# A change to a kernel

A Trainium2 kernel in Tile for eight cores. Each change is traced through the code before it is run; then its result is given, and at the end why.

## The inputs

From the reference program:

~~~python
kernel_name = 'mk_sandwich_d1_jaxref_r8_531cce'
~~~

The reference program's inputs, by name, type and shape, before any split over the cores:

~~~text
L0_attn_x: bfloat16 [4, 1024, 128]
L0_attn_wq: bfloat16 [128, 32]
L0_attn_bq: bfloat16 [32]
L0_attn_wqc: bfloat16 [32, 0]
L0_attn_bqc: bfloat16 [0]
L0_attn_wqr: bfloat16 [128, 128]
L0_attn_bqr: bfloat16 [128]
L0_attn_wkv: bfloat16 [128, 32]
L0_attn_bkv: bfloat16 [32]
L0_attn_wkr: bfloat16 [128, 128]
L0_attn_bkr: bfloat16 [128]
L0_attn_wkc: bfloat16 [32, 0]
L0_attn_bkc: bfloat16 [0]
L0_attn_wv: bfloat16 [32, 128]
L0_attn_bv: bfloat16 [128]
L0_attn_wo: bfloat16 [128, 128]
L0_attn_bo: bfloat16 [128]
L0_ffn_ln_scale: bfloat16 [128]
L0_ffn_ln_bias: bfloat16 [128]
L0_ffn_gate_w: bfloat16 [8, 128]
L0_ffn_Wg: bfloat16 [8, 128, 256]
L0_ffn_Wu: bfloat16 [8, 128, 256]
L0_ffn_Wd: bfloat16 [8, 256, 128]
L0_ffn_sWg: bfloat16 [128, 256]
L0_ffn_sWu: bfloat16 [128, 256]
L0_ffn_sWd: bfloat16 [256, 128]
~~~

## The kernel

This version passes the check below.

~~~python
import math
import numpy as np
import ml_dtypes
import concourse.bass as bass
import concourse.tile as tile
from concourse import mybir
F32 = mybir.dt.float32
BF16 = mybir.dt.bfloat16
ACT = mybir.ActivationFunctionType
ALU = mybir.AluOpType
NE = 8
SCALE = 1.0 / math.sqrt(8.0)
def input_shard_spec():
    return {"L0_attn_x": (("core_a", "core_b"), None, None)}
def _tables():
    inv = 1.0 / 10000.0 ** (np.arange(0, 128, 2, dtype=np.float32) / 128)
    ang = np.arange(1024, dtype=np.float32)[:, None] * inv[None, :]
    emb = np.concatenate([ang, ang], axis=-1)
    cos = np.cos(emb).T.astype(np.float32)
    sin = np.sin(emb).T.astype(np.float32)
    sin[:64] *= -1.0
    cs = np.stack([cos, sin], axis=1)
    own = cs.reshape(128, 2, 4, 2, 2, 64)
    csk = cs.reshape(128, 2, 4, 256)
    csm = np.stack([np.concatenate([csk, own[:, :, :, :, h, :].reshape(128, 2, 4, 128)], axis=3).transpose(0, 2, 1, 3)
                    for h in range(2)])
    i = np.arange(128)[:, None] % 64
    k = np.arange(128)[None, :]
    ml = np.stack([np.where((k - 64 * h >= 1) & (np.minimum(k - 64 * h - 1, 63) == i), -30000.0, 0.0) for h in range(2)])
    mr = (i >= np.arange(64)[None, :]).astype(np.float32)
    dm = np.concatenate([ml, np.stack([mr, mr])], axis=2)
    bf = ml_dtypes.bfloat16
    return csm.astype(bf), dm.astype(bf)
def kernel(tc, ins, outs):
    nc = tc.nc
    out = outs[0]
    g = {k: ins["L0_" + k] for k in (
        "attn_x", "attn_wqr", "attn_bqr", "attn_wkv", "attn_bkv", "attn_wkr", "attn_bkr",
        "attn_wv", "attn_bv", "attn_wo", "attn_bo", "ffn_ln_scale", "ffn_ln_bias",
        "ffn_gate_w", "ffn_Wg", "ffn_Wu", "ffn_Wd", "ffn_sWg", "ffn_sWu", "ffn_sWd")}
    x = g["attn_x"]
    csm_np, dm_np = _tables()
    csm_d = nc.inline_tensor(csm_np, name="csm_tab")
    dm_d = nc.inline_tensor(dm_np, name="dm_tab")
    idb_d = nc.inline_tensor(np.eye(128).astype(ml_dtypes.bfloat16), name="idb_tab")
    idf_d = nc.inline_tensor(np.eye(128).astype(np.float32), name="idf_tab")
    pm = np.zeros((128, 8), np.float32)
    for p in range(128):
        pm[p, (p // 8) % 8] = 1.0
    pm_d = nc.inline_tensor(np.repeat(pm[:, :, None], 128, axis=2).astype(ml_dtypes.bfloat16), name="pm_tab")
    half = nc.sync.partition_id() % 2
    half_pe = nc.tensor.partition_id() % 2
    from contextlib import ExitStack
    with ExitStack() as es:
        cst = es.enter_context(tc.sbuf_pool(name="cst", bufs=1))
        wrk = es.enter_context(tc.sbuf_pool(name="wrk", bufs=2))
        hpool = es.enter_context(tc.sbuf_pool(name="hp", bufs=4))
        ppool = es.enter_context(tc.sbuf_pool(name="pp", bufs=8))
        big = es.enter_context(tc.psum_pool(name="big", bufs=2))
        accp = es.enter_context(tc.psum_pool(name="accp", bufs=1))
        gup = es.enter_context(tc.psum_pool(name="gup", bufs=2))
        sml = es.enter_context(tc.psum_pool(name="sml", bufs=1))
        def T(shape, dt, name):
            return cst.tile(shape, dt, name=name)
        xk = T([128, 8, 128], BF16, "xk")
        xr = x[0].rearrange("(j p) e -> p j e", p=128)
        idb = T([128, 128], BF16, "idb")
        wk = T([128, 192], BF16, "wk")
        wq = T([128, 192], BF16, "wq")
        csm = T([128, 4, 2, 384], BF16, "csm")
        brow = T([128, 4, 192], BF16, "brow")
        oneb = T([128, 256], BF16, "oneb")
        rowb = T([10, 128], BF16, "rowb")
        wkv = T([128, 128], BF16, "wkv")
        wv = T([128, 128], BF16, "wv")
        xo = T([128, 4, 128], BF16, "xo")
        dm = T([128, 192], BF16, "dm")
        pmk = T([128, 8, 128], BF16, "pmk")
        idf = T([128, 128], F32, "idf")
        wob = T([128, 128], BF16, "wob")
        bo1 = T([1, 128], BF16, "bo1")
        vz = T([128, 8, 4, 160], BF16, "vz")
        epsc = T([128, 1], F32, "epsc")
        dum = T([128, 1], F32, "dum")
        EN = mybir.EngineType
        ends = {}
        def later(inst, eng):
            tc.add_manual_dep(inst.ins, ends[eng].ins.name, NOSYNC, reason="after the head")
            return inst
        NOSYNC = mybir.DependencyInfo(mybir.DependencyClass.NoSync, mybir.DependencyReason.DATA)
        with tc.manual_schedule(engines={EN.DVE, EN.PE, EN.Activation, EN.Pool}):
            nc.vector.memset(epsc[:], 1e-5)
            nc.vector.memset(oneb[:], 1.0)
            nc.gpsimd.memset(brow[:].bitcast(F32), 0.0)
            nc.gpsimd.memset(wkv[:], 0.0)
            nc.gpsimd.memset(wv[:], 0.0)
            dps = sml.tile([128, 512], F32, name="dps", tag="sml")
            nc.tensor.matmul(dps[:, 0:128], lhsT=oneb[:, 0:128], rhs=oneb[:].rearrange("p (a w) -> p a w", a=2)[:, bass.ds(half_pe, 1), :], start=True, stop=True)
            for n in range(22):
                nc.tensor.matmul(dps[:, 0:256], lhsT=oneb[:, 0:128], rhs=oneb[:], start=True, stop=True)
            for j in range(8):
                nc.vector.memset(vz[:, j].bitcast(F32), 0.0)
            mhalf = T([128, 8], F32, "mhalf")
            nc.gpsimd.memset(mhalf[:], -0.5)
            nc.sync.dma_start(out=xk[:, 0:2, :], in_=xr[:, 0:2, :])
            nc.scalar.activation(dum[:], epsc[:], ACT.Gelu)
            nc.sync.dma_start(out=xk[:, 2:4, :], in_=xr[:, 2:4, :])
            nc.sync.dma_start(out=wk[:, 0:128], in_=g["attn_wkr"][:, :])
            nc.gpsimd.dma_start(out=brow[0:1, 0, 0:128], in_=g["attn_bkr"][:].unsqueeze(0))
            nc.gpsimd.dma_start(out=brow[0:1, 1, 0:128], in_=g["attn_bqr"][:].unsqueeze(0))
            nc.sync.dma_start(out=wq[:, 0:128], in_=g["attn_wqr"][:, :])
            nc.scalar.dma_start(out=xk[:, 4:8, :], in_=xr[:, 4:8, :])
            nc.scalar.dma_start(out=idb[:], in_=idb_d[:, :])
            nc.gpsimd.dma_start(out=brow[0:1, 2, 0:32], in_=g["attn_bkv"][:].unsqueeze(0))
            nc.gpsimd.dma_start(out=brow[0:1, 3, 0:128], in_=g["attn_bv"][:].unsqueeze(0))
            nc.sync.dma_start(out=csm[:, 0], in_=csm_d[bass.ds(half, 1), :, 0].squeeze(0))
            nc.scalar.dma_start(out=wkv[:, 0:32], in_=g["attn_wkv"][:, :])
            nc.sync.dma_start(out=csm[:, 1], in_=csm_d[bass.ds(half, 1), :, 1].squeeze(0))
            nc.sync.dma_start(out=wv[0:32, :], in_=g["attn_wv"][:, :])
            nc.sync.dma_start(out=pmk[:], in_=pm_d[:, :, :])
            nc.sync.dma_start(out=csm[:, 2:4], in_=csm_d[bass.ds(half, 1), :, 2:4].squeeze(0))
            nc.sync.dma_start(out=dm[:], in_=dm_d[bass.ds(half, 1), :, :].squeeze(0))
            nc.sync.dma_start(out=wob[:], in_=g["attn_wo"][:, :])
            nc.sync.dma_start(out=bo1[:], in_=g["attn_bo"][:].unsqueeze(0))
            nc.sync.dma_start(out=rowb[0:8, :], in_=g["ffn_gate_w"][:, :])
            nc.sync.dma_start(out=rowb[8:9, :], in_=g["ffn_ln_scale"][:].unsqueeze(0))
            nc.sync.dma_start(out=rowb[9:10, :], in_=g["ffn_ln_bias"][:].unsqueeze(0))
            xov = x[0].rearrange("(c a h r) e -> h a r c e", a=2, h=2, r=64)
            for a in range(2):
                nc.sync.dma_start(out=xo[64 * a:64 * a + 64, :, :], in_=xov[bass.ds(half, 1), a].squeeze(0))
            nc.sync.dma_start(out=idf[:], in_=idf_d[:, :])
            WG = T([128, 9, 256], BF16, "WG")
            WU = T([128, 9, 256], BF16, "WU")
            WD = T([128, 9, 2, 128], BF16, "WD")
            nc.sync.dma_start(out=WG[:, 8, :], in_=g["ffn_sWg"][:, :])
            nc.sync.dma_start(out=WU[:, 8, :], in_=g["ffn_sWu"][:, :])
            nc.sync.dma_start(out=WD[:, 8], in_=g["ffn_sWd"][:, :].rearrange("(i p) d -> p i d", p=128))
            nc.sync.dma_start(out=WG[:, 0:8, :], in_=g["ffn_Wg"].rearrange("n e i -> e n i"))
            nc.sync.dma_start(out=WU[:, 0:8, :], in_=g["ffn_Wu"].rearrange("n e i -> e n i"))
            for i in range(2):
                nc.sync.dma_start(out=WD[:, 0:8, i, :], in_=g["ffn_Wd"][:, 128 * i:128 * i + 128, :].rearrange("n p d -> p n d"))
            st = T([128, 8, 6], F32, "st")
            mv = T([128, 8, 2], F32, "mv")
            rs = T([128, 8], F32, "rs")
            sd = T([128, 8], F32, "sd")
            xn = T([128, 8, 128], BF16, "xn")
            xnT = T([128, 8, 128], BF16, "xnT")
            xnv = xnT[:].rearrange("p j (h r) -> p j h r", h=2)
            kq = T([128, 4, 384], BF16, "kq")
            qz = T([128, 8, 512], BF16, "qz")
            ckv = T([128, 1024], BF16, "ckv")
            gelus = []
            slow = [False]
            kqm = T([128, 3, 384], BF16, "kqm")
            kqx = T([128, 3], F32, "kqx")
            hb = T([128, 16], BF16, "hb")
            gflag = T([1, 1], mybir.dt.int32, "gflag")
            def bound():
                later(nc.vector.tensor_tensor(kqm[:, 0:2], kq[:, 0:2, :], kq[:, 2:4, :], ALU.max), "DVE")
                nc.vector.tensor_tensor(kqm[:, 2], kqm[:, 0], kqm[:, 1], ALU.max)
                nc.vector.reduce_max(kqx[:], kqm[:, 2].rearrange("p (n w) -> p n w", w=128), axis=mybir.AxisListType.X)
                later(nc.gpsimd.memset(hb[:], 0.0), "Pool")
                for i in range(2):
                    later(nc.gpsimd.tensor_copy(hb[64 * i:64 * i + 64, 8 * i:8 * i + 8], pmk[64 * i:64 * i + 64, :, 0]), "Pool")
                nc.vector.tensor_scalar(kqx[:], kqx[:], 1.0e15, 0.25, ALU.min, ALU.max)
                nc.gpsimd.tensor_tensor(yb[0][:, 128:130], kqx[:, 0:2], kqx[:, 2:3].to_broadcast([128, 2]), ALU.mult)
            def verdict():
                bd = sml.tile([16, 16], F32, name="bd", tag="sml")
                nc.tensor.matmul(bd[:], lhsT=hb[:], rhs=ev[0][:, :, 128:130], start=True, stop=True)
                over = wrk.tile([16, 16], F32, name="over")
                cnt = wrk.tile([16, 1], F32, name="cnt")
                nc.vector.tensor_scalar(over[:], bd[:], 60.0 * math.sqrt(8.0), None, ALU.is_gt)
                nc.vector.reduce_sum(cnt[:], over[:], axis=mybir.AxisListType.X)
                tot = sml.tile([1, 1], F32, name="tot", tag="sml")
                nc.tensor.matmul(tot[:], lhsT=cnt[:], rhs=ones[0:16, 0:1], start=True, stop=True)
                nc.vector.tensor_copy(gflag[:], tot[:])
            def st_stats(s):
                for j in (2 * s, 2 * s + 1):
                    nc.vector.bn_stats(st[:, j, :], xk[:, j, :])
                for j in (2 * s, 2 * s + 1):
                    nc.vector.bn_aggr(mv[:, j, :], st[:, j, :])
                sl = slice(2 * s, 2 * s + 2)
                nc.vector.tensor_scalar(sd[:, sl], mv[:, sl, 1], 1e-5, None, ALU.add)
                ends["Pool"] = nc.gpsimd.tensor_tensor(rs[:, sl], sd[:, sl], mhalf[:, 0:2], ALU.pow)
            tps = {}
            def st_norm(s):
                sl = slice(2 * s, 2 * s + 2)
                tp = tps[s] = gup.tile([128, 2, 128], BF16, name="tp", tag="gu")
                for i in range(2):
                    j = 2 * s + i
                    nc.vector.tensor_scalar(xn[:, j, :], xk[:, j, :], mv[:, j, 0:1], rs[:, j:j + 1], ALU.subtract, ALU.mult)
                    nc.tensor.transpose(tp[:, i, :], xn[:, j, :], idb[:])
            Ms, vvs, ts = {}, {}, {}
            def st_xnT(s):
                nc.scalar.copy(xnT[:, 2 * s:2 * s + 2, :], tps[s][:])
            def st_mm(s):
                M = Ms[s] = big.tile([128, 2, 512], F32, name="M", tag="big")
                for i in (1, 0):
                    for (w_, n, c0, wd, rhs) in ((wk, 0, 0, 256, xnT[:, 2 * s:2 * s + 2, :]),
                                                 (wq, 1, 256, 128, xnv[:, 2 * s:2 * s + 2, bass.ds(half_pe, 1), :])):
                        o = M[:, i, c0:c0 + wd]
                        nc.tensor.matmul(o, lhsT=w_[:, 64 * i:64 * i + 128], rhs=rhs, start=True, stop=False)
                        nc.tensor.matmul(o, lhsT=brow[:, n, 64 * i:64 * i + 128], rhs=oneb[:, 0:wd], start=False, stop=True)
                for i in range(2):
                    nc.tensor.matmul(M[:, i, 384:512], lhsT=wkv[:], rhs=xnT[:, 2 * s + i, :], start=True, stop=False)
                    nc.tensor.matmul(M[:, i, 384:512], lhsT=brow[:, 2, 0:128], rhs=oneb[:, 0:128], start=False, stop=True)
            def st_bt(s):
                bt = wrk.tile([128, 384], BF16, name="bt")
                t1 = wrk.tile([128, 384], BF16, name="t1")
                t2 = wrk.tile([128, 384], BF16, name="t2")
                ts[s] = t1, t2
                nc.scalar.copy(bt[:], Ms[s][:, 1, 0:384])
                nc.gpsimd.tensor_tensor(t2[:], bt[:], csm[:, s, 1, :], ALU.mult)
            def st_t1(s):
                nc.vector.tensor_tensor(ts[s][0][:], Ms[s][:, 0, 0:384], csm[:, s, 0, :], ALU.mult)
            def st_add(s):
                nc.vector.tensor_add(ts[s][0][:], ts[s][0][:], ts[s][1][:])
            def st_kq(s):
                gelus.append(nc.scalar.activation(kq[:, s, :], ts[s][0][:], ACT.Gelu))
            def st_ckv(s):
                gelus.append(nc.scalar.activation(ckv[:, 256 * s:256 * s + 256].rearrange("p (i k) -> p i k", i=2), Ms[s][:, :, 384:512], ACT.Gelu))
            def st_qz(s):
                nc.vector.tensor_tensor(qz[:, :, 128 * s:128 * s + 128], kq[:, s, 256:384].unsqueeze(1).to_broadcast([128, 8, 128]), pmk[:], ALU.mult)
            def st_v(s):
                if s % 2 == 0:
                    pool_, tag_ = ((accp, "acc"), (sml, "sml"))[s // 2]
                    vvs[s] = pool_.tile([128, 2, 2, 128], F32, name="vv", tag=tag_)
                    vvs[s + 1] = vvs[s]
                for i in range(2):
                    j = 2 * s + i
                    ends["PE"] = nc.tensor.matmul(vvs[s][:, s % 2, i, :], lhsT=ckv[:, 128 * j:128 * j + 128], rhs=wv[:], start=True, stop=True)
            def st_vz(s):
                for i in range(2):
                    j = 2 * s + i
                    ends["DVE"] = nc.vector.tensor_copy(vz[:, j].rearrange("p r (m w) -> p r m w", w=40)[:, :, :, 0:8],
                                          vvs[s][:, s % 2, i, :].rearrange("p (r m d) -> p r m d", r=4, m=4))
            def fill(n):
                for _ in range(n):
                    nc.tensor.matmul(dps[:, 0:256], lhsT=oneb[:, 0:128], rhs=oneb[:], start=True, stop=True)
            st_stats(0)
            nc.gpsimd.tensor_copy(wk[:, 128:192], wk[:, 0:64])
            nc.gpsimd.tensor_copy(brow[0:1, 0:2, 128:192], brow[0:1, 0:2, 0:64])
            st_stats(1)
            nc.gpsimd.tensor_copy(wq[:, 128:192], wq[:, 0:64])
            st_stats(2)
            st_norm(0)
            st_xnT(0)
            fill(2)
            st_stats(3)
            st_norm(1)
            st_xnT(1)
            st_mm(0)
            st_norm(2)
            st_bt(0)
            st_xnT(2)
            st_mm(1)
            st_norm(3)
            st_t1(0)
            st_bt(1)
            st_xnT(3)
            st_ckv(0)
            st_add(0)
            st_t1(1)
            st_kq(0)
            st_mm(2)
            st_v(0)
            st_bt(2)
            st_add(1)
            st_qz(0)
            st_ckv(1)
            st_kq(1)
            st_t1(2)
            st_mm(3)
            st_v(1)
            st_bt(3)
            st_add(2)
            st_qz(1)
            st_ckv(2)
            st_kq(2)
            st_t1(3)
            st_vz(0)
            st_add(3)
            st_ckv(3)
            st_kq(3)
            st_qz(2)
            st_v(2)
            st_v(3)
            st_vz(1)
            st_qz(3)
            st_vz(2)
            st_vz(3)
        em = T([128, 4, 32], BF16, "em")
        ones = T([128, 128], F32, "ones")
        ebase = T([128, 8], F32, "ebase")
        mr8 = T([128, 4, 8], F32, "mr8")
        later(nc.gpsimd.memset(em[:], 0.0), "Pool")
        for m in range(4):
            later(nc.gpsimd.memset(em[:, m, 8 * m:8 * m + 8], 1.0), "Pool")
        later(nc.gpsimd.memset(ones[:], 1.0), "Pool")
        later(nc.gpsimd.memset(ebase[:], math.e), "Pool")
        later(nc.gpsimd.memset(mr8[:], 3.0e38), "Pool")
        wst = T([128, 6], F32, "wst")
        wmv = T([128, 2], F32, "wmv")
        wo32 = T([128, 128], F32, "wo32")
        bo32 = T([1, 128], F32, "bo32")
        colb = T([128, 10], F32, "colb")
        gws = T([128, 8], F32, "gws")
        gwl = T([128, 8], F32, "gwl")
        gcb = T([128, 8], F32, "gcb")
        bst = T([1, 6], F32, "bst")
        bob = T([128, 128], F32, "bob")
        bmv = T([1, 2], F32, "bmv")
        bvc = T([128, 1], F32, "bvc")
        def consts():
            later(nc.vector.bn_stats(wst[:], wob[:]), "DVE")
            nc.vector.bn_aggr(wmv[:], wst[:])
            nc.vector.tensor_scalar(wo32[:], wob[:], wmv[:, 0:1], None, ALU.subtract)
            later(nc.vector.bn_stats(bst[:], bo1[:]), "DVE")
            nc.vector.bn_aggr(bmv[:], bst[:])
            nc.vector.tensor_scalar(bo32[:], bo1[:], bmv[:, 0:1], None, ALU.subtract)
            cb_ps = sml.tile([128, 10], BF16, name="cb_ps", tag="sml")
            later(nc.tensor.transpose(cb_ps[:], rowb[:], idb[0:10, 0:10]), "PE")
            nc.vector.tensor_copy(colb[:], cb_ps[:])
            bc_ps = sml.tile([128, 1], F32, name="bc_ps", tag="sml")
            later(nc.tensor.matmul(bc_ps[:], lhsT=brow[:, 3, 0:128], rhs=oneb[:, 0:1], start=True, stop=True), "PE")
            nc.vector.tensor_copy(bvc[:], bc_ps[:])
            bw_ps = sml.tile([1, 128], F32, name="bw_ps", tag="sml")
            nc.tensor.matmul(bw_ps[:], lhsT=bvc[:], rhs=wo32[:], start=True, stop=True)
            nc.vector.tensor_add(bo32[:], bo32[:], bw_ps[:])
            bb_ps = sml.tile([128, 128], F32, name="bb_ps", tag="sml")
            nc.tensor.matmul(bb_ps[:], lhsT=ones[0:1, :], rhs=bo32[:], start=True, stop=True)
            nc.vector.tensor_copy(bob[:], bb_ps[:])
            nc.vector.tensor_scalar(gws[:], colb[:, 0:8], colb[:, 8:9], None, ALU.mult)
            nc.vector.tensor_scalar(gwl[:], colb[:, 0:8], colb[:, 9:10], None, ALU.mult)
            gc_ps = sml.tile([128, 8], F32, name="gc_ps", tag="sml")
            nc.tensor.matmul(gc_ps[:], lhsT=ones[:], rhs=gwl[:], start=True, stop=True)
            nc.vector.tensor_copy(gcb[:], gc_ps[:])
        yb = [T([128, 130 if c == 0 else 128], BF16, f"yb{c}") for c in range(4)]
        ev = [T([128, 8, 130 if c == 0 else 128], BF16, f"ev{c}") for c in range(4)]
        ysl = T([128, 4, 128], BF16, "ysl")
        evs = T([128, 8, 512], BF16, "evs")
        ccs = ExitStack()
        es.callback(ccs.close)
        cc = ccs.enter_context(tc.collective(replica_groups=[list(range(8))], shared_outs=[e_[:] for e_ in ev], sems=4))
        ov = out.rearrange("b (c a h r) e -> c a h r b e", a=2, h=2, r=64)
        def share(c):
            inc = cc.remote_dma_broadcast_einops(ev[c][:], yb[c][:], remote_sem=cc.sems[c], repeat="R p f -> S p R f")
            cc.wait_inc(cc.sems[c], inc, acquire=[ev[c][:]])
            if c < 3:
                stores(c, ev[c][:, :, 0:128])
        def stores(c, src):
            for a in range(2):
                for h in range(2):
                    eng = nc.scalar if c == 3 and a == 1 else nc.sync
                    eng.dma_start(out=ov[c, a, h], in_=src[64 * a:64 * a + 64].rearrange("r (b h) e -> r h b e", h=2)[:, h])
        def groups_of(c):
            per_m = [[(m, j, 2 * c if j <= 2 * c else 2 * c + 1, 128 if j <= 2 * c else 64) for j in range(2 * c + 2)] for m in range(4)]
            if c == 0:
                gs = [per_m[0] + per_m[1], per_m[2] + per_m[3]]
            elif c == 1:
                gs = per_m
            elif c == 2:
                gs = []
                for h in range(2):
                    gs += [per_m[2 * h][0:4], per_m[2 * h + 1][0:4], per_m[2 * h][4:6] + per_m[2 * h + 1][4:6]]
            else:
                gs = []
                for m in range(4):
                    gs += [per_m[m][0:4], per_m[m][4:8]]
            res = []
            for gr in gs:
                o, lst = 0, []
                for (m, j, q0, w) in gr:
                    lst.append((m, j, q0, w, o))
                    o += w
                res.append((lst, o))
            return res
        def emit_scores(c, lst, W):
            Ps = []
            for rp in range(2):
                S = big.tile([128, 2, 512], F32, name="S", tag="big")
                P = ppool.tile([128, 2, 512], BF16, name="P")
                for (m, j, q0, w, off) in lst:
                    for i in range(2):
                        pe(nc.tensor.matmul(S[:, i, off:off + w],
                                            lhsT=kq[64 * i:64 * i + 64, j // 2, 128 * (j % 2):128 * (j % 2) + 128],
                                            rhs=qz[64 * i:64 * i + 64, 4 * rp + m, 64 * q0:64 * q0 + w], start=True, stop=(j < 2 * c),
                                            skip_group_check=True))
                    if j >= 2 * c:
                        for i in range(2):
                            pe(nc.tensor.matmul(S[:, i, off:off + 64], lhsT=dm[64 * i:64 * i + 64, 0:128], rhs=dm[64 * i:64 * i + 64, 128:192],
                                                start=False, stop=True, skip_group_check=True))
                exps.append(nc.scalar.activation(P[:, :, 0:W], S[:, :, 0:W], ACT.Exp, scale=SCALE))
                ei = exps[-1]
                if c == 0:
                    for gi_ in gelus:
                        tc.add_manual_dep(ei.ins, gi_.ins.name, mybir.DependencyInfo(mybir.DependencyClass.NoSync, mybir.DependencyReason.DATA),
                                          reason="table order")
                Ps.append(P)
                yield Ps
        accs, started = {}, {}
        last_pe = [None]
        exps = []
        pe_order = [True]
        def pe(inst):
            if pe_order[0]:
                if last_pe[0] is not None:
                    tc.add_manual_dep(inst.ins, last_pe[0].ins.name, NOSYNC, reason="PE order")
                last_pe[0] = inst
            return inst
        def emit_av(c, lst, Ps, last):
            if c not in accs:
                accs[c] = accp.tile([128, 2, 128], F32, name="acc", tag="acc")
                started[c] = [False] * 4
            acc = accs[c]
            for idx, (m, j, q0, w, off) in enumerate(lst):
                c0 = 64 * (q0 - 2 * c)
                for t in range(2):
                    for r in range(4):
                        lw = vz[:, j, r, 32 * m:32 * m + 32] if t == 0 else em[:, m, :]
                        pe(nc.tensor.matmul(acc[32 * r:32 * r + 32, t, c0:128], lhsT=lw, rhs=Ps[r % 2][:, r // 2, off:off + w],
                                            start=not started[c][r], stop=(last and idx == len(lst) - 1 and t == 1),
                                            skip_group_check=True))
                        started[c][r] = True
        def ln_stats(src, name):
            s6 = wrk.tile([128, 6], F32, name=name + "s6")
            m2 = wrk.tile([128, 2], F32, name=name + "m2")
            v = wrk.tile([128, 1], F32, name=name + "v")
            r_ = wrk.tile([128, 1], F32, name=name + "r")
            nc.vector.bn_stats(s6[:], src)
            nc.vector.bn_aggr(m2[:], s6[:])
            nc.vector.tensor_scalar(v[:], m2[:, 1:2], 1e-5, None, ALU.add)
            nc.gpsimd.tensor_tensor(r_[:], v[:], mhalf[:, 0:1], ALU.pow)
            return m2, r_
        fs = {}
        work = []
        finals = []
        def front(c, src, f):
            m2, r_ = ln_stats(src, "a")
            yield
            x1 = f["x1"] = wrk.tile([128, 128], F32, name="x1")
            nc.vector.scalar_tensor_tensor(x1[:], in0=src, scalar=r_[:], in1=xo[:, c, :], op0=ALU.mult, op1=ALU.add)
            m1, r1 = ln_stats(x1[:], "b")
            yield
            xf = f["xf"] = wrk.tile([128, 128], F32, name="xf")
            (nc.gpsimd if c < 3 else nc.vector).tensor_scalar(xf[:], x1[:], m1[:, 0:1], r1[:], ALU.subtract, ALU.mult)
            rv = wrk.tile([128, 1], F32, name="rv")
            r2 = f["r2"] = wrk.tile([128, 1], F32, name="r2")
            nc.gpsimd.tensor_tensor(rv[:], r1[:], r1[:], ALU.mult)
            nc.gpsimd.tensor_tensor(rv[:], rv[:], m1[:, 1:2], ALU.mult)
            nc.gpsimd.tensor_scalar(rv[:], rv[:], 1.0, 1e-5, ALU.mult, ALU.add)
            nc.gpsimd.tensor_tensor(r2[:], rv[:], mhalf[:, 0:1], ALU.pow)
            yield
        def project(oT):
            a_ps = sml.tile([128, 128], F32, name="a_ps", tag="sml")
            pe(nc.tensor.matmul(a_ps[:], lhsT=oT[:], rhs=wo32[:], start=True, stop=True))
            a_sb = wrk.tile([128, 128], F32, name="a_sb")
            nc.vector.tensor_add(a_sb[:], a_ps[:], bob[:])
            return a_sb
        def logits(c, f):
            lg = f["lg"] = wrk.tile([128, 8], F32, name="lg")
            t8 = f["t8"] = wrk.tile([128, 8], F32, name="t8")
            lg_ps = f["lg_ps"]
            nc.vector.scalar_tensor_tensor(lg[:], in0=lg_ps[:], scalar=f["r2"][:], in1=gcb[:], op0=ALU.mult, op1=ALU.add)
            nc.vector.max(t8[:], lg[:])
        def select(c, f):
            nsel = f["nsel"] = wrk.tile([128, 8], F32, name="nsel")
            nc.vector.tensor_copy(mr8[:, c, 0:2], f["t8"][:, 0:2])
            nc.vector.match_replace(out=nsel[:], in_to_replace=mr8[:, c, :], in_values=f["lg"][:], imm_value=3.0e38)
        def weights(f, ex, z):
            w = f["w"] = wrk.tile([128, 8], F32, name="w")
            s2 = wrk.tile([128, 1], F32, name="s2")
            nc.vector.scalar_tensor_tensor(w[:], in0=f["nsel"][:], scalar=3.0e38, in1=ex[:], op0=ALU.is_equal, op1=ALU.mult)
            nc.vector.reduce_sum(s2[:], w[:], axis=mybir.AxisListType.X)
            nc.vector.scalar_tensor_tensor(s2[:], in0=z[:], scalar=1e-5, in1=s2[:], op0=ALU.mult, op1=ALU.add)
            nc.vector.reciprocal(s2[:], s2[:])
            nc.vector.tensor_scalar(w[:], w[:], s2[:], None, ALU.mult)
        def guarded():
            slow[0] = True
            del work[:], tq[:], hq[:], finals[:]
            neg = T([128, 256], F32, "neg")
            msk = T([128, 2, 128], mybir.dt.uint32, "msk")
            mps = gup.tile([128, 512], F32, name="mps", tag="gu")
            nc.vector.memset(neg[:], -1.0e37)
            nc.vector.memset(msk[0:64, 1, :], 1)
            nc.vector.memset(msk[64:128, 0, :], 0)
            for a in range(2):
                nc.tensor.matmul(mps[64 * a:64 * a + 64, 0:128], lhsT=dm[64 * a:64 * a + 64, 128:192], rhs=dm[64 * a:64 * a + 64, 0:128], start=True, stop=True)
                nc.vector.tensor_scalar(msk[64 * a:64 * a + 64, a, :], mps[64 * a:64 * a + 64, 0:128], -1.0, None, ALU.is_lt)
            for c in range(4):
                nk = 2 * c + 2
                op = sml.tile([128, 2, 128], F32, name="oa_s", tag="sml")
                for m in range(4):
                    for r in range(4):
                        i, m8 = r // 2, 4 * (r % 2) + m
                        S = big.tile([128, 1024], F32, name="S_s", tag="big")
                        for s in range(c + 1):
                            nc.tensor.matmul(S[:, 256 * s:256 * s + 256], lhsT=qz[64 * i:64 * i + 64, m8, 128 * c:128 * c + 128],
                                             rhs=kq[64 * i:64 * i + 64, s, 0:256], start=True, stop=True)
                        nc.vector.copy_predicated(S[:, 256 * c:256 * c + 256], msk[:].rearrange("p a k -> p (a k)"), neg[:])
                        mx = wrk.tile([128, 1], F32, name="mx_s")
                        nc.vector.reduce_max(mx[:], S[:, 0:128 * nk], axis=mybir.AxisListType.X)
                        nc.vector.tensor_scalar(mx[:], mx[:], -SCALE, None, ALU.mult)
                        Pq = wrk.tile([128, 1024], BF16, name="P_s")
                        nc.scalar.activation(Pq[:, 0:128 * nk], S[:, 0:128 * nk], ACT.Exp, scale=SCALE, bias=mx[:])
                        pt = gup.tile([128, 8, 128], BF16, name="pt_s", tag="gu")
                        for j in range(nk):
                            nc.tensor.transpose(pt[:, j, :], Pq[:, 128 * j:128 * j + 128], idb[:])
                        Pk = wrk.tile([128, 8, 128], BF16, name="Pk_s")
                        nc.scalar.copy(Pk[:, 0:nk], pt[:, 0:nk])
                        for t in range(2):
                            for j in range(nk):
                                lw = vz[:, j, r, 32 * m:32 * m + 32] if t == 0 else em[:, m, :]
                                nc.tensor.matmul(op[32 * r:32 * r + 32, t, :], lhsT=lw, rhs=Pk[:, j, :], start=(m == 0 and t == 0 and j == 0),
                                                 stop=(m == 3 and t == 1 and j == nk - 1), skip_group_check=True)
                oa = wrk.tile([128, 2, 128], F32, name="oa")
                nc.vector.tensor_copy(oa[:], op[:])
                for _ in chain(c, oa):
                    pass
                while work or tq or hq:
                    unit_experts()
                while finals:
                    step(finals)
            with tc.collective(replica_groups=[list(range(8))], shared_outs=[evs[:]], sems=1) as c2:
                inc = c2.remote_dma_broadcast_einops(evs[:], ysl[:].rearrange("p c e -> p (c e)"), remote_sem=c2.sems[0], repeat="R p f -> S p R f")
                c2.wait_inc(c2.sems[0], inc, acquire=[evs[:]])
            for c in range(3):
                stores(c, evs[:, :, 128 * c:128 * c + 128])
            nc.vector.tensor_copy(ev[3][:], evs[:, :, 384:512])
        def chain(c, oa):
            f = fs[c] = {}
            rden = wrk.tile([128, 128], F32, name="rden")
            oT = wrk.tile([128, 128], F32, name="oT")
            nc.vector.reciprocal(rden[:, 0:64], oa[:, 1, 0:64])
            yield
            yield
            nc.vector.reciprocal(rden[:, 64:128], oa[:, 1, 64:128])
            nc.gpsimd.tensor_mul(oT[:], oa[:, 0, :], rden[:])
            yield
            yield
            yield
            yield
            yield
            a_sb = project(oT)
            fr = front(c, a_sb[:], f)
            next(fr)
            yield
            yield
            next(fr)
            yield
            yield
            next(fr)
            yield
            yield
            yield
            yield
            yield
            yield
            xfp = sml.tile([128, 128], F32, name="xfp", tag="sml")
            pe(nc.tensor.transpose(xfp[:], f["xf"][:], idf[:]))
            xfT = wrk.tile([128, 128], F32, name="xfT")
            xfb = f["xfb"] = wrk.tile([128, 128], BF16, name="xfb")
            nc.vector.tensor_copy(xfT[:], xfp[:])
            nc.vector.tensor_copy(xfb[:], xfT[:])
            yield
            work.extend((c, e) for e in (8, 0, 1, 2, 3, 4, 5, 6, 7))
            f["fo"] = [wrk.tile([128, 128], F32, name=f"fo{n}") for n in range(2)]
            f["used"] = [False, False]
            yield
            lg_ps = f["lg_ps"] = sml.tile([128, 8], F32, name="lg_ps", tag="sml")
            pe(nc.tensor.matmul(lg_ps[:], lhsT=xfT[:], rhs=gws[:], start=True, stop=True))
            logits(c, f)
            nmx = wrk.tile([128, 1], F32, name="nmx")
            nc.vector.tensor_scalar(nmx[:], f["t8"][:, 0:1], -1.0, None, ALU.mult)
            select(c, f)
            yield
            ex = wrk.tile([128, 8], F32, name="ex")
            z = wrk.tile([128, 1], F32, name="z")
            nc.scalar.activation(ex[:], f["lg"][:], ACT.Exp, bias=nmx[:], accum_out=z[:])
            yield
            yield
            yield
            weights(f, ex, z)
            yield
        def add_y(f, n, e, y):
            fo, used = f["fo"][n], f["used"]
            if e == 8:
                nc.vector.tensor_copy(fo[:], y)
            elif not used[n]:
                nc.vector.tensor_scalar(fo[:], y, f["w"][:, e:e + 1], None, ALU.mult)
            else:
                nc.vector.scalar_tensor_tensor(fo[:], in0=y, scalar=f["w"][:, e:e + 1], in1=fo[:], op0=ALU.mult, op1=ALU.add)
            used[n] = True
        def down(y, h_, e_):
            for i in range(2):
                pe(nc.tensor.matmul(y, lhsT=h_[:, 128 * i:128 * i + 128], rhs=WD[:, e_, i, :], start=(i == 0), stop=(i == 1)))
        def gate_up(o, c, e):
            for k_, W_ in ((0, WG), (1, WU)):
                for i in range(2):
                    pe(nc.tensor.matmul(o[:, 256 * k_ + 128 * i:256 * k_ + 128 * i + 128], lhsT=W_[:, e, 128 * i:128 * i + 128], rhs=fs[c]["xfb"][:],
                                        start=True, stop=True))
        def final(c):
            f = fs[c]
            fo = f["fo"][0]
            if f["used"][1]:
                nc.vector.tensor_add(fo[:], fo[:], f["fo"][1][:])
            m3, r3 = ln_stats(fo[:], "c")
            yield
            eng = nc.gpsimd if c < 3 else nc.vector
            eng.tensor_scalar(fo[:], fo[:], m3[:, 0:1], r3[:], ALU.subtract, ALU.mult)
            eng.tensor_add(ysl[:, c] if slow[0] else yb[c][:, 0:128], fo[:], f["x1"][:])
            if not slow[0]:
                share(c)
            yield
        tq, hq = [], []
        def unit_experts():
            new, y = None, None
            if work:
                c, e = work.pop(0)
                gu = gup.tile([128, 512], F32, name="gu", tag="gu")
                gate_up(gu, c, e)
                th = hpool.tile([128, 256], BF16, name="th")
                nc.scalar.activation(th[:], gu[:, 0:256], ACT.Tanh, scale=0.5)
                new = (c, e, gu, th)
            if hq:
                c2, e2, h2 = hq.pop(0)
                y = sml.tile([128, 128], F32, name="y1", tag="sml")
                down(y[:], h2, e2)
            if tq:
                product()
            if y is not None:
                add_y(fs[c2], 0, e2, y[:])
                if e2 == 7:
                    finals.append(final(c2))
            if new:
                tq.append(new)
        def product():
            c1, e1, gu1, th1 = tq.pop(0)
            h1 = hpool.tile([128, 256], BF16, name="h1")
            nc.vector.scalar_tensor_tensor(h1[:], in0=th1[:], scalar=1.0, in1=gu1[:, 0:256], op0=ALU.add, op1=ALU.mult)
            nc.vector.scalar_tensor_tensor(h1[:], in0=h1[:], scalar=0.5, in1=gu1[:, 256:512], op0=ALU.mult, op1=ALU.mult)
            hq.append((c1, e1, h1))
        def step(q):
            while q:
                try:
                    return next(q[0]) or 0
                except StopIteration:
                    q.pop(0)
            return 0
        sets = [(c, lst, W, gi == len(groups_of(c)) - 1) for c in range(4) for gi, (lst, W) in enumerate(groups_of(c))]
        consts()
        bound()
        avq = []
        cq = []
        def flush_av(u):
            if avq and (u is None or avq[0][0] <= u):
                _, c, lst, Ps, last = avq.pop(0)
                emit_av(c, lst, Ps, last)
                if last and c < 3:
                    oa = wrk.tile([128, 2, 128], F32, name="oa")
                    nc.vector.tensor_copy(oa[:], accs[c][:])
                    cq.append(chain(c, oa))
        EN = mybir.EngineType
        u = 0
        for (c, lst, W, lastg) in sets:
            for rp, Ps in enumerate(emit_scores(c, lst, W)):
                flush_av(u)
                step(cq)
                step(cq)
                unit_experts()
                step(finals)
                u += 1
            h = (len(lst) + 1) // 2
            avq.append((u + 1, c, lst[:h], Ps, False))
            avq.append((u + 2, c, lst[h:], Ps, lastg))
        while avq:
            flush_av(None)
        while cq:
            step(cq)
        pe_order[0] = False
        with tc.manual_schedule(engines={EN.DVE, EN.PE, EN.Activation, EN.Pool}):
            def tail_experts(c, items, slots):
                f = fs[c]
                pairs = [items[i:i + 2] for i in range(0, len(items), 2)]
                ys = []
                slots = list(slots)
                def new_y():
                    slots.append(slots.pop(0))
                    pool_, tag_ = slots[-1]
                    return pool_.tile([128, 2, 128], F32, name="y", tag=tag_)
                def load(pair):
                    gu = big.tile([128, 2, 512], F32, name="gu2", tag="big")
                    for _ in range(dummies[0]):
                        nc.tensor.matmul(gu[:, 0, :], lhsT=qz[:, 0, 0:128], rhs=qz[:, 1, :], start=True, stop=True)
                    for n, e in enumerate(pair):
                        gate_up(gu[:, n], c, e)
                    th = hpool.tile([128, 2, 256], BF16, name="th2")
                    nc.scalar.activation(th[:, 0:len(pair)], gu[:, 0:len(pair), 0:256], ACT.Silu)
                    return pair, gu, th
                def sums():
                    for n, e, y in ys.pop(0):
                        add_y(f, n, e, y)
                nxt = load(pairs.pop(0)) if pairs else None
                yield
                mine = [h for h in hq if h[0] == c]
                if mine:
                    y = new_y()
                    for n, (_, e_, h_) in enumerate(mine):
                        down(y[:, n, :], h_, e_)
                    ys.append([(n, e_, y[:, n, :]) for n, (_, e_, h_) in enumerate(mine)])
                while nxt:
                    pair, gu, th = nxt
                    n2 = len(pair)
                    nxt = load(pairs.pop(0)) if pairs else None
                    h1 = hpool.tile([128, 2, 256], BF16, name="h2")
                    nc.vector.tensor_mul(h1[:, 0:n2], th[:, 0:n2], gu[:, 0:n2, 256:512])
                    y = new_y()
                    for n, e in enumerate(pair):
                        down(y[:, n, :], h1[:, n], e)
                    yield
                    while len(ys) == 1 and "w" not in f:
                        yield True
                    if ys:
                        sums()
                        yield
                    ys.append([(n, e, y[:, n, :]) for n, e in enumerate(pair)])
                while "w" not in f:
                    yield True
                while ys:
                    sums()
                yield from final(c)
            def tail_chain(c, warm):
                f = fs[c] = {}
                rden = wrk.tile([128, 128], F32, name="rden")
                oT = wrk.tile([128, 128], F32, name="oT")
                oa = accs[c]
                nc.vector.reciprocal(rden[:, 0:64], oa[:, 1, 0:64])
                nc.vector.reciprocal(rden[:, 64:128], oa[:, 1, 64:128])
                nc.vector.tensor_mul(oT[:], oa[:, 0, :], rden[:])
                warm(3)
                a_sb = project(oT)
                d = accp.tile([128, 512], F32, name="dps", tag="acc")
                def busy(n):
                    for _ in range(n):
                        nc.tensor.matmul(d[:], lhsT=qz[:, 0, 0:128], rhs=qz[:, 1, :], start=True, stop=True)
                busy(2)
                for n, _ in enumerate(front(c, a_sb[:], f)):
                    if n == 0:
                        verdict()
                    yield 1
                    busy(2)
                xfp = sml.tile([128, 128], F32, name="xfp", tag="sml")
                nc.tensor.transpose(xfp[:], f["xf"][:], idf[:])
                yield 1
                xfT = wrk.tile([128, 128], F32, name="xfT")
                xfb = f["xfb"] = wrk.tile([128, 128], BF16, name="xfb")
                nc.vector.tensor_copy(xfT[:], xfp[:])
                nc.scalar.copy(xfb[:], xfp[:])
                f["fo"] = [wrk.tile([128, 128], F32, name=f"fo{n}") for n in range(2)]
                f["used"] = [False, False]
                lg_ps = f["lg_ps"] = sml.tile([128, 8], F32, name="lg_ps", tag="sml")
                nc.tensor.matmul(lg_ps[:], lhsT=xfT[:], rhs=gws[:], start=True, stop=True)
                last = tail_experts(c, [8, 0, 1, 2, 3, 4, 5, 6, 7], [(accp, "acc"), (sml, "sml")])
                next(last)
                yield 1
                eq.insert(0, last)
                logits(c, f)
                ex = wrk.tile([128, 8], F32, name="ex")
                z = wrk.tile([128, 1], F32, name="z")
                nc.vector.tensor_scalar(ex[:], f["lg"][:], f["t8"][:, 0:1], None, ALU.subtract)
                nc.gpsimd.tensor_tensor(ex[:], ebase[:], ex[:], ALU.pow)
                select(c, f)
                yield 3
                nc.vector.reduce_sum(z[:], ex[:], axis=mybir.AxisListType.X)
                weights(f, ex, z)
                yield 0
            def warm(n):
                d = gup.tile([128, 512], F32, name="dps", tag="gu")
                for _ in range(n):
                    nc.tensor.matmul(d[:, 0:512], lhsT=qz[:, 0, 0:128], rhs=qz[:, 1, :], start=True, stop=True)
            left = [e for (c_, e) in work]
            while tq:
                product()
            dummies = [0]
            eq = finals + [tail_experts(2, left, [(gup, "gu"), (gup, "gu")])]
            def piece():
                for gen in list(eq):
                    try:
                        if not next(gen):
                            return gen
                    except StopIteration:
                        eq.remove(gen)
                return None
            next(eq[-1])
            for n in tail_chain(3, warm):
                for _ in range(n):
                    piece()
            dummies[0] = 0
            while eq:
                gen = piece()
                if len(eq) > 1 and gen is eq[0]:
                    eq.append(eq.pop(0))
        ccs.close()
        fl = nc.values_load(gflag[0:1, 0:1], min_val=0, max_val=256, skip_runtime_bounds_check_because="a count of 256 comparisons")
        with tc.If(fl > 0, preferred_fallthrough_block=False):
            guarded()
        stores(3, ev[3][:])
~~~

## The check

Each version is built for the chip and then run in the instruction-level simulator with its race detector on. The run must end, and the outputs must be finite and agree with the reference within bounds. A version can fail by a data race, a semaphore race, a deadlock, NaN or inf, wrong values, a read of memory that it has not written, or a refusal by the build. The simulator fills memory that was never written with NaN and refuses most reads of bytes that still belong to an earlier tile. Tile gives a tile its slot at its first write; tiles of one tag take their slots in the order in which the code first writes them, while other ready work may be reordered; a deadlock over slots is found when the kernel is built.

## Change 1, to the kernel above

~~~diff
--- before.py
+++ after.py
@@ -254,6 +254,7 @@
             st_bt(0)
             st_xnT(2)
             st_mm(1)
+            fill(5)
             st_norm(3)
             st_t1(0)
             st_bt(1)
@@ -263,6 +264,7 @@
             st_t1(1)
             st_kq(0)
             st_mm(2)
+            fill(5)
             st_v(0)
             st_bt(2)
             st_add(1)
@@ -271,6 +273,7 @@
             st_kq(1)
             st_t1(2)
             st_mm(3)
+            fill(5)
             st_v(1)
             st_bt(3)
             st_add(2)
@@ -285,6 +288,7 @@
             st_qz(2)
             st_v(2)
             st_v(3)
+            fill(5)
             st_vz(1)
             st_qz(3)
             st_vz(2)
@@ -662,8 +666,14 @@
                     cq.append(chain(c, oa))
         EN = mybir.EngineType
         u = 0
+        warmups = {1: 7, 2: 0, 3: 0}
         for (c, lst, W, lastg) in sets:
             for rp, Ps in enumerate(emit_scores(c, lst, W)):
+                if u in warmups:
+                    if u == 1:
+                        wps = sml.tile([128, 512], F32, name="wps", tag="sml")
+                    for _ in range(warmups[u]):
+                        pe(nc.tensor.matmul(wps[:], lhsT=qz[:, 0, 0:128], rhs=qz[:, 1, :], start=True, stop=True))
                 flush_av(u)
                 step(cq)
                 step(cq)
~~~

### Trace

1. Hunks in order.
 - Hunks 1 to 4 add `fill(5)` on PE after `st_mm(1)`, `st_mm(2)`, `st_mm(3)` and `st_v(3)`. Each writes `dps[:, 0:256]`, a tile of pool `sml`, tag "sml".
 - Hunk 5 adds `warmups = {1: 7, 2: 0, 3: 0}` and, at u = 1, a tile `wps` [128, 512] F32, tag "sml", with seven matmuls through `pe`.

2. Operands. `fill` runs `nc.tensor.matmul(dps[:, 0:256], lhsT=oneb[:, 0:128], rhs=oneb[:], start=True, stop=True)`. `oneb` is [128, 256] BF16, written by `nc.vector.memset(oneb[:], 1.0)` ahead of everything. The output is 256 fp32 columns, 1 KiB, inside one bank. The operands are legal.

3. Slots of tag "sml". The pool is `tc.psum_pool(name="sml", bufs=1)`, so one slot serves the tag. PSUM totals: `big` has 2 x [128, 2, 512] F32 = 2 x 4 KiB = 4 banks, `accp` 1, `gup` 2, `sml` 1. That is all 8 banks the Trainium skill's PSUM page gives, so no spare bank exists. `dps` takes the "sml" slot at its first matmul, before the 22 warm-up matmuls.

4. Who takes that slot next? In `st_v`, `if s % 2 == 0` picks `((accp, "acc"), (sml, "sml"))[s // 2]`. For s = 0 the `vv` tile is in `accp`; s = 1 reuses it. For s = 2, s // 2 = 1, so `vvs[2]` is a new tile in pool `sml`, tag "sml", and `vvs[3] = vvs[2]`. Its first write is the s = 2, i = 0 matmul of `st_v(2)`.

5. First trip: `fill(5)` after `st_mm(1)`. Calls so far: `st_norm`, `st_xnT`, `st_mm`, `st_bt`; none takes "sml". `tp` is in `gup`, `M` in `big`. `dps` still holds its slot, and the write is an overwrite with `start=True`. Nothing reads `dps`, so five matmuls only take PE time.

6. Middle trips: after `st_mm(2)` comes `st_v(0)`, in `accp`; after `st_mm(3)` comes `st_v(1)`, the same `accp` tile. Both fills precede `st_v(2)` in code order. These two close on the `accp` choice in `st_v`.

7. Last trip. The code now reads `st_v(2)`, `st_v(3)`, `fill(5)`, `st_vz(1)`. The fill writes `dps` after `vvs[2]` has had its first write in code order. Can the slot be handed over earlier? A tile is released only once all its accessors are done, and the accessors of `dps` now include these five matmuls. So `vvs[2]` cannot get the slot until the five have run.

8. Can PE run the five first? The section is `tc.manual_schedule(engines={EN.DVE, EN.PE, EN.Activation, EN.Pool})`, which keeps PE in the written order. The matmul of `st_v(2)` stands ahead of `fill(5)` on PE. It waits for the release of `dps`; the release waits for matmuls behind it on the same queue. That is a cycle with no other slot to break it. In the passing code the last access of `dps` was `fill(2)` after `st_xnT(0)`, long before `st_v(2)`, so the release came first there.

9. Could it be a silent overwrite of `vv` instead? That would need `dps` to be released with accesses still to come; release depends on every accessor, so the slot is not reassigned beneath the fill. The wait is what results, and a cycle over slots is found at the build.

10. Hunk 5, briefly. At u = 1 (c = 0, first group, rp = 1) `wps` is [128, 512] F32 = 2 KiB, one bank. Its "sml" predecessors are from `consts()`, the last being `gc_ps`, read by `nc.vector.tensor_copy(gcb[:], gc_ps[:])`. At u = 2 and 3 the loop count is 0, so there is no later access. `qz[:, 0, 0:128]` and `qz[:, 1, :]` are fully written by `st_qz(0..3)`. The next "sml" tile comes from a `chain`, which begins only after the last `flush_av` of c = 0, later on. `wps` is full-width start/stop and unread. No fault.

11. Weighing. Hunks 1 to 3 and 5 hold. The fourth `fill(5)` makes `dps` outlive the first write of `vvs[2]` in a one-slot tag on an engine held to code order; this is certain on every schedule. The forecast is a deadlock over the "sml" slot, expected while the kernel is built.

Verdict before the run: it deadlocks (chance of passing: 3 in 100).

### Result

The version deadlocked.

~~~text
concourse.bass_interp.DeadlockException: Deadlock detected!
Tile vv_397 (needed by I-398, InstMatmult from kernel.py::231) is waiting for a slot of tag 'sml' of pool 'sml' (bufs=1); all of that tag's slots are held by dps_148.
If the tiles on a line above must be live at the same time, raise bufs= for their tag or give some of them another tag.
Core 0, ins I-399, InstMatmult from kernel.py::231 deadlocked waiting for instruction I-398, InstMatmult from kernel.py::231 to start in instruction I-399
Core 0, ins I-400, InstMatmult from kernel.py::231 deadlocked waiting for instruction I-398, InstMatmult from kernel.py::231 to start in instruction I-400
Core 0, ins I-402, InstMatmult from kernel.py::239 deadlocked waiting for instruction I-401, InstMatmult from kernel.py::231 to start in instruction I-402
Core 0, ins I-403, InstMatmult from kernel.py::239 deadlocked waiting for instruction I-402, InstMatmult from kernel.py::239 to start in instruction I-403
Core 0, ins I-404, InstMatmult from kernel.py::239 deadlocked waiting for instruction I-403, InstMatmult from kernel.py::239 to start in instruction I-404
Core 0, ins I-405, InstMatmult from kernel.py::239 deadlocked waiting for instruction I-404, InstMatmult from kernels/tile_own_f
~~~

## Trying a fix

Steps 7 and 8 found it: vv_397, needed by I-398 of `st_v(2)`, waits for the "sml" slot of dps_148, while the last `fill(5)`, from I-402, stands behind I-398 to I-401. The message is cut after I-404. That fill must precede `st_v(2)`.

~~~diff
--- before.py
+++ after.py
@@ -287,7 +287,7 @@
             st_kq(3)
             st_qz(2)
+            fill(5)
             st_v(2)
             st_v(3)
-            fill(5)
             st_vz(1)
             st_qz(3)
~~~

All writes of `dps` now precede the first write of `vvs[2]`, so the slot is released before PE reaches `st_v(2)`. All four fills and the seven `wps` matmuls stay, and PSUM stays at 8 banks. The remaining risk is `wps`, which the build had not reached: it follows `gc_ps` in "sml", whose matmul is outside the `pe` chain, and has no later access, so a second deadlock is unlikely. Chance of passing: 93 in 100.

The patched version passed the check.

The pass confirms that moving the last `fill(5)` ahead of `st_v(2)` removes the cycle, which cures the fault; hunk 5 passed with it, and no run tested it alone. The patched version was not run on a chip. Given up is a fill after `st_v(3)`. "That fill must precede `st_v(2)`" is too strong: by the slot rule, that `fill` could keep its place if it wrote its own tile in `gup`, tag "gu", as `warm` does.

## Why change 1 failed

A tile's slot is released only after every access to that tile, and an engine listed in `tc.manual_schedule` keeps the written order. With `bufs=1` in pool `sml`, a tile's last access must therefore stand before the next tile's first write on that engine. The passing kernel met this: `fill` wrote `dps` there too, but its only call was `fill(2)` after `st_xnT(0)`, ahead of `st_v(2)`.

On a chip. The build stops while the instructions are being ordered, so no program exists and nothing reaches a chip.

The trace in hindsight. The forecast was right. Steps 7 and 8 decided it, and the run settles the doubt of step 9: the slot is waited for, not reassigned.

Step 2 has one false phrase: `oneb` is written "ahead of everything". `nc.vector.memset(epsc[:], 1e-5)` stands before it; `oneb` is only written before its first PE use, and the finding is untouched. Step 5's list of the calls so far is incomplete: it leaves out `st_stats` and `fill(2)`, neither of which takes a new "sml" tile.

The counts hold: 4 + 1 + 2 + 1 banks, seven `wps` matmuls at u = 1, zero at u = 2 and 3. Step 10 cleared `wps`; the patched version leaves it in place and passed.

To carry over. When a change adds a later access to a tile, on an engine held to the written order, check whether that access now stands behind the first write of the tile that needs the same slot. With `bufs=1` that is the next tile of the tag; with more buffers, it is the tile for which no other slot can be freed.
